# A change to a kernel

A Trainium2 kernel in raw Bass. Each change is traced through the code before it is run; then its result is given, and at the end why.

## The inputs

The reference program's inputs, by name, type and shape:

~~~text
L0_attn_x: float32 [16, 256, 256]
L0_attn_w_q_down: float32 [192, 256]
L0_attn_q_norm_w: float32 [192]
L0_attn_w_q_nope: float32 [2048, 192]
L0_attn_w_q_rope: float32 [1024, 192]
L0_attn_w_kv_down: float32 [64, 256]
L0_attn_kv_norm_w: float32 [64]
L0_attn_w_k_nope: float32 [2048, 64]
L0_attn_w_v_up: float32 [2048, 64]
L0_attn_w_k_rope: float32 [64, 256]
L0_attn_w_o: float32 [256, 2048]
L0_ffn_up_kernel: float32 [256, 1024]
L0_ffn_up_bias: float32 [1024]
L0_ffn_down_kernel: float32 [1024, 256]
L0_ffn_down_bias: float32 [256]
~~~

## The kernel

This version passes the check below. Parts that the changes do not touch are left out, as marked.

~~~python
import math
from contextlib import ExitStack
import concourse.bass as bass
from concourse import mybir
F32, F16, BF16, I32 = mybir.dt.float32, mybir.dt.float16, mybir.dt.bfloat16, mybir.dt.int32
ALU, ACT, AX = mybir.AluOpType, mybir.ActivationFunctionType, mybir.AxisListType
P = 128
B, S, HID = 16, 256, 256
NH, NOPE, ROPE, VD = 16, 128, 64, 128
QC, KVC, FF = 192, 64, 1024
HD = KVC + ROPE
QT = S // P
CT = HID // P
QB = QC - P
QUAD = 4
NQ = NH // QUAD
PAIRS = NH // 2
FT = FF // P
BLOCK = 32
DOWN = QC + KVC + ROPE
SCALE = (NOPE + ROPE) ** -0.5
LN_EPS, RMS_EPS = 1e-5, 1e-6
UP = 64.0
# ... lines 24 to 27 left out
SLOTS = [
    ([("OT", 0), ("ln1", 0)], [("QT", 6)]),
    ([("QT", 7), ("ln1x", 0)], [("OT", 1)]),
    ([("xT", 0)], []),
    ([("OT", 2)], [("D", 0)]),
    ([("D", 1)], [("OT", 3), ("scale", 0)]),
    ([], [("scale", 1), ("projA", 0)]),
    ([("KT", 0)], [("proj", 0)]),
# ... lines 36 to 39 left out
    ([("Q", 4), ("split", 0)], [("QT", 2), ("up", 2), ("gelu", 1)]),
    ([("up", 3), ("Q", 5), ("split", 1)], [("QT", 3), ("gelu", 2)]),
    ([("Q", 6), ("split", 2), ("gelu", 3)], [("QT", 4), ("split", 3)]),
    ([("Q", 7)], [("downA", 0), ("down", 0)]),
    ([("QT", 5)], []),
# ... lines 45 to 68 stand in the diff
FRONT_TASKS = ("ln1", "ln1x", "xT", "D", "scale", "KT", "cT", "Q", "QT")
BACK_TASKS = ("OT", "projA", "proj", "ln2", "x2T", "up", "gelu", "split", "downA", "down")
# ... lines 71 to 78 stand in the diff
    def __init__(self, const, pair=None):
        self.const, self.pair, self.parity = const, pair, const % 2
    def plus(self, d):
        return Batch(self.const + d, self.pair)
    def at(self, per, extra):
        v = per * self.const + extra
        return v if self.pair is None else self.pair * (2 * per) + v
    def first(self):
        return self.pair is None and self.const == 0
    def real(self):
        return self.pair is not None or 0 <= self.const < B
def part(b, slot, i):
    if slot < 0:
        b, slot = b.plus(-1), NH - 1
    jobs = []
    if b.pair is None and b.const < 0:
        return jobs
    for j in SLOTS[slot][i]:
        n = b if j in OWN else b.plus(1) if j[0] in FRONT_TASKS else b.plus(-1)
# ... lines 98 to 103 stand in the diff
def preparations(b, slot, i):
    if slot < 0:
        b, slot = b.plus(-1), NH - 1
    return PREP_SLOTS[slot][i] if b.first() else []
def wait(eng, sem, value):
    if isinstance(value, int) and value <= 0:
        return
    eng.wait_ge(sem, value)
def build(nc, x, w_q_down, q_norm_w, w_q_nope, w_q_rope, w_kv_down, kv_norm_w, w_k_nope, w_v_up,
          w_k_rope, w_o, up_kernel, up_bias, down_kernel, down_bias, rope_table, out):
    ctx = ExitStack()
    with ctx:
        def sb(name, shape, dt=F32):
            return ctx.enter_context(nc.sbuf_tensor(name, shape, dt))
        def sem(name):
            return ctx.enter_context(nc.semaphore(name))
# ... lines 120 to 122 left out
        wdT = sb("wdT", [P, CT, DOWN])
        wa_hi = sb("wa_hi", [P, NH * HD], F16)
        wa_lo = sb("wa_lo", [P, NH * HD], F16)
        wb_hh = sb("wb_hh", [P, NH * HD], F16)
        wb_lo = sb("wb_lo", [QB, NH * HD], F16)
        n_hi = sb("n_hi", [P, PAIRS, HID], F16)
        n_lo = sb("n_lo", [P, PAIRS, HID], F16)
        up_q = sb("up_q", [P, CT, FF], BF16)
        dn_q = sb("dn_q", [P, FT, HID], BF16)
        ub = sb("ub", [P, FT])
# ... lines 133 to 174 left out
        gu = [sb(f"gu{i}", [P, 2, S]) for i in range(2)]
        gv = sb("gv", [P, 2, S])
# ... lines 177 to 182 left out
        def carve(at, n, dt=F32):
# ... lines 184 to 192 left out
        wf_a = carve(0, 2048).rearrange("p (h c) -> p h c", h=NH)
        wf_b = carve(2048, 2048).rearrange("p (h c) -> p h c", h=NH)
# ... lines 195 to 197 left out
        wo_n = sb("wo_n", [P, 2, CT, 4 * VD])
# ... lines 199 to 211 left out
        qn_a, qn_b = small[:, 16:17], small[0:QB, 17:18]
        qs_a, qs_b = small[:, 18:19], small[0:QB, 19:20]
        qr_a, qr_b = small[:, 20:21], small[0:QB, 21:22]
        kvn_c = small[:, 22:23]
        kvn_r = sb("kvn_r", [P, KVC])
# ... lines 217 to 219 left out
        ident_zeroed, ident_made, ident16_made = sem("ident_zeroed"), sem("ident_made"), sem("ident16_made")
        wd_loaded, wq_loaded, wv_loaded = sem("wd_loaded"), sem("wq_loaded"), sem("wv_loaded")
        wo_loaded = [sem(f"wo_loaded{i}") for i in range(2)]
        norms_loaded, vec_loaded, rope_loaded = sem("norms_loaded"), sem("vec_loaded"), sem("rope_loaded")
        up_loaded, dn_loaded = sem("up_loaded"), sem("dn_loaded")
        consts_set = sem("consts_set")
# ... lines 226 to 232 stand in the diff
        xf_loaded = sem("xf_loaded")
        xb_loaded = sem("xb_loaded")
        ln_stats = [sem("ln1_stats"), sem("ln2_stats")]
        ln_aggr = [sem("ln1_aggr"), sem("ln2_aggr")]
        ln_eps_added = [sem("ln1_eps_added"), sem("ln2_eps_added")]
        ln_rstd = [sem("ln1_rstd"), sem("ln2_rstd")]
        xn_ready, x2n_ready = sem("xn_ready"), sem("x2n_ready")
        front_filled, front_act, front_dve = sem("front_filled"), sem("front_act"), sem("front_dve")
        back_filled, back_act, back_dve = sem("back_filled"), sem("back_act"), sem("back_dve")
        rms_eps_added, rms_ready = sem("rms_eps_added"), sem("rms_ready")
        kr_parts, kr_ready = sem("kr_parts"), sem("kr_ready")
        latents_ready, c_hi_ready, c_ready = sem("latents_ready"), sem("c_hi_ready"), sem("c_ready")
        qr_parts, qtok_ready = sem("qr_parts"), sem("qtok_ready")
        logits_ready, max_found, bias_ready = sem("logits_ready"), sem("max_found"), sem("bias_ready")
        probs_ready, probsT_ready = sem("probs_ready"), sem("probsT_ready")
        pt_hi_ready, pt_lo_ready = sem("pt_hi_ready"), sem("pt_lo_ready")
        pv_done, rinv_ready, o_ready = sem("pv_done"), sem("rinv_ready"), sem("o_ready")
        x1_ready, x1b_ready = sem("x1_ready"), sem("x1b_ready")
        gv_ready, gw_ready, gz_ready, gt_ready, g_raw, g_hi_ready, g_ready = (
# ... lines 252 to 263 stand in the diff
            return prep_banks[i % 6] if i < early else b_bank
        def before(i):
            if i < early:
                return i - 6 if i >= 6 else None
            return i - 1 if i > early else early - 1 - (early - 1 - 5) % 6
        def prep_count(i):
            return sum(j[2] == prep[i][2] for j in prep[:i + 1])
        def prep_free(pe, i):
            if before(i) is not None:
                pe.wait_ge(prep_act if prep[before(i)][2] == "act" else prep_dve, prep_count(before(i)))
        def front_bank(n, j):
            return f_bank[(NF * n.parity + FRONT.index(j)) % 2]
        def free_front(pe, n, j):
            k = FRONT.index(j) - 2
# ... lines 278 to 280 left out
            old = FRONT[k]
            if old[0] in ACT_LAST:
                pe.wait_ge(front_act, m.at(NF, FRONT.index(old) + 1))
            else:
                pe.wait_ge(front_dve, m.at(NFD, FRONT_DVE.index(old) + 1))
        def free_back(pe, n, j):
            k = BACK.index(j) - 1
            m = n if k >= 0 else n.plus(-1)
            if m.pair is None and m.const < 0:
                pe.wait_ge(prep_act, prep_count(len(prep) - 1))
                return
            old = BACK[k]
            if old[0] in ACT_LAST:
                pe.wait_ge(back_act, m.at(NBA, BACK_ACT.index(old) + 1))
            else:
                pe.wait_ge(back_dve, m.at(NBD, BACK_DVE.index(old) + 1))
        def flat(a):
            return a.rearrange("p a b -> p (a b)")
        def blocks_of(a):
            return a.rearrange("p (n e) -> p n e", e=BLOCK)
# ... lines 301 to 306 stand in the diff
        outr = out.rearrange("b (t p) c -> b p t c", p=P)
        @block.sync
        def _(sp):
            def load_front(n):
                wait(sp, xn_ready, n.at(QT, 0))
# ... lines 312 to 316 left out
            def load_back(n):
                wait(sp, x1_ready, n.at(1, 0))
# ... lines 319 to 324 left out
            sp.dma_start(wd_n[0:QB, 1, :], w_q_down[P:QC, :]).then_inc(wd_loaded, 16)
            sp.dma_start(wd_n[QB:P, 1, :], w_kv_down).then_inc(wd_loaded, 16)
            load_front(Batch(0))
# ... lines 328 to 336 left out
            sp.wait_ge(prep_filled, prep_at["rb", 1] + 1)
            sp.dma_start(w_nat.rearrange("p (m f) -> p m f", m=CT),
                         up_kernel.rearrange("(m p) f -> p m f", p=P)).then_inc(up_loaded, 16)
            load_front(Batch(1))
            sp.wait_ge(prep_filled, prep_at["upT", 3] + 1)
            sp.dma_start(w_nat.rearrange("p (m d) -> p m d", m=FT),
                         down_kernel.rearrange("(m p) d -> p m d", p=P)).then_inc(dn_loaded, 16)
            for k in (2, 3):
                sp.wait_ge(prep_filled, prep_at["wo", 2 * k - 3] + 1)
# ... lines 346 to 351 left out
            iteration(Batch(1))
            with sp.Fori(0, B // 2 - 2) as pair:
                iteration(Batch(2, pair))
                iteration(Batch(3, pair))
            for b in range(B - 2, B + 1):
                iteration(Batch(b))
            sp.wait_ge(stored, 16 * B)
        @block.gpsimd
        def _(pool):
# ... lines 361 to 365 left out
                pool.memset(ap, v).then_inc(consts_set, 1)
            def maximum(k):
                pool.wait_ge(max_asked, k + 1)
                pool.partition_all_reduce(mx[:, 2 * k + 8:2 * k + 10], mx[:, 2 * k:2 * k + 2], P,
# ... lines 370 to 376 stand in the diff
                elif kind == "blocks":
                    pool.wait_ge(blocks_ready, k + 1)
                    pool.tensor_tensor(blocks_of(w_x), blocks_of(w_T), spread(blk[:, 2, :]),
                                       ALU.mult).then_inc(x_scaled, 1)
                    pool.wait_ge(sign_ready, k + 1)
                    pool.tensor_tensor(blocks_of(w_16[:]), blocks_of(w_16[:]), spread(blk[:, 3, :]),
                                       ALU.mult).then_inc(step_ready, 1)
# ... lines 384 to 390 left out
            def task(n, j):
                kind, k = j
                if kind == "ln1" or kind == "ln2":
                    if kind == "ln2":
# ... lines 395 to 397 left out
                        pool.tensor_tensor(x1b[:], x1[:], db[:].unsqueeze(1).to_broadcast([P, QT, HID]),
                                           ALU.add).then_inc(x1b_ready, 1)
                    ln(n, int(kind == "ln2"))
                elif kind == "D":
                    pool.wait_ge(front_act, n.at(NF, FRONT.index(j) + 1))
# ... lines 403 to 405 left out
                    r = raw[:, k, QC + KVC:DOWN]
                    pool.tensor_tensor(kr[:, 0, :], r, rope[:, k, 0, :], ALU.mult).then_inc(kr_parts, 1)
                    h = ROPE // 2
                    pool.tensor_tensor(kr[:, 1, 0:h], r[:, h:ROPE], rope[:, k, 1, 0:h],
                                       ALU.mult).then_inc(kr_parts, 1)
                    pool.tensor_tensor(kr[:, 1, h:ROPE], r[:, 0:h], rope[:, k, 1, h:ROPE],
                                       ALU.mult).then_inc(kr_parts, 1)
                    pool.wait_ge(kr_parts, n.at(3 * QT, 3 * k + 3))
                    pool.tensor_tensor(kt[:, k, KVC:HD], kr[:, 0, :], kr[:, 1, :],
                                       ALU.add).then_inc(kr_ready, 1)
                elif kind == "Q":
                    pool.wait_ge(front_act, n.at(NF, FRONT.index(j) + 1))
                    q, t, hf = qtok[k % 4][:, :, KVC:HD], k % 2, ROPE // 2
                    cos, sin = rope[:, t, 0, :], rope[:, t, 1, :]
                    pool.tensor_tensor(qr[k % 2][:, 0], q, cos.unsqueeze(1).to_broadcast([P, QUAD, ROPE]),
                                       ALU.mult).then_inc(qr_parts, 1)
                    pool.tensor_tensor(qr[k % 2][:, 1, :, 0:hf], q[:, :, hf:ROPE],
                                       sin[:, 0:hf].unsqueeze(1).to_broadcast([P, QUAD, hf]),
                                       ALU.mult).then_inc(qr_parts, 1)
                    pool.tensor_tensor(qr[k % 2][:, 1, :, hf:ROPE], q[:, :, 0:hf],
                                       sin[:, hf:ROPE].unsqueeze(1).to_broadcast([P, QUAD, hf]),
                                       ALU.mult).then_inc(qr_parts, 1)
# ... lines 428 to 437 stand in the diff
                    pool.wait_ge(gw_ready, n.at(4, k + 1))
                    pool.tensor_tensor(gz[:], gw[:], u, ALU.mult).then_inc(gz_ready, 1)
# ... lines 440 to 450 stand in the diff
                        for j in preparations(b, slot, i):
                            prep_task(j)
                        for n, j in part(b, slot, i):
                            task(n, j)
            pool.wait_ge(vec_loaded, 16 * 2)
            iteration(Batch(0))
            iteration(Batch(1))
            with pool.Fori(0, B // 2 - 2) as pair:
                iteration(Batch(2, pair))
                iteration(Batch(3, pair))
            for b in range(B - 2, B + 1):
                iteration(Batch(b))
        @block.scalar
        def _(act):
            act.dma_start(qn_a, q_norm_w[0:P].unsqueeze(1)).then_inc(norms_loaded, 16)
            act.dma_start(qn_b, q_norm_w[P:QC].unsqueeze(1)).then_inc(norms_loaded, 16)
            act.dma_start(kvn_r[:], kv_norm_w.unsqueeze(0).to_broadcast([P, KVC])).then_inc(norms_loaded, 16)
            act.dma_start(kvn_c[0:KVC], kv_norm_w.unsqueeze(1)).then_inc(norms_loaded, 16)
            act.dma_start(kvn_c[KVC:P], kv_norm_w.unsqueeze(1)).then_inc(norms_loaded, 16)
            act.dma_start(rope[:], rope_table.rearrange("(t p) w c -> p t w c", p=P)).then_inc(rope_loaded, 16)
            act.dma_start(ub_n[:], up_bias.rearrange("(f p) -> f p", p=P)).then_inc(vec_loaded, 16)
            act.dma_start(db[:], down_bias.unsqueeze(0).to_broadcast([P, HID])).then_inc(vec_loaded, 16)
            act.wait_ge(ident_made, 1)
# ... lines 474 to 483 stand in the diff
                    ins = act.activation(woT[:, k % 2].rearrange("p h c -> p (h c)"), src[:], ACT.Copy)
                elif kind == "n":
                    if k == 0:
                        act.wait_ge(norms_loaded, 16 * 5)
                    ins = act.activation(nf[:, 2 * k:2 * k + 2, :].rearrange("p j c -> p (j c)"), src[:],
                                         ACT.Copy, scale=kvn_c)
                elif kind in ("upT", "dnT"):
                    ins = act.activation(w_T[:, 512 * k:512 * (k + 1)], src[:], ACT.Copy)
                elif kind == "upB":
                    ins = act.activation(up_q[:, k, :], src[:].bitcast(BF16), ACT.Copy)
                else:
                    ins = act.activation(dn_q[:, 4 * k:4 * k + 4, :].rearrange("p f d -> p (f d)"),
                                         src[:].bitcast(BF16), ACT.Copy)
                ins.then_inc(prep_act, 1)
            def prep_task(j):
# ... lines 499 to 504 stand in the diff
                        act.wait_ge(prep_filled, prep_at["upB", CT - 1] + 1)
                    act.activation(w_16[:], w_T, ACT.Sign).then_inc(sign_ready, 1)
                    act.wait_ge(x_scaled, k + 1)
                    act.activation(w_x, w_x, ACT.Abs).then_inc(x_abs, 1)
            def task(n, j):
                kind, k = j
                if kind in ("xT", "D", "KT", "cT", "Q", "QT"):
                    src = front_bank(n, j)
                    act.wait_ge(front_filled, n.at(NF, FRONT.index(j) + 1))
                    if kind == "xT":
                        act.activation(xT[:], src[:].rearrange("p (m s) -> p m s", m=CT),
                                       ACT.Copy).then_inc(front_act, 1)
                    elif kind == "D":
                        act.activation(sq[:, k, 0:QC], src[:, 0:QC], ACT.Square, scale=QC ** -0.5,
                                       accum_out=ssq[:, k, 0:1])
                        act.activation(sq[:, k, QC:QC + KVC], src[:, QC:QC + KVC], ACT.Square, scale=KVC ** -0.5,
                                       accum_out=ssq[:, k, 1:2])
                        act.activation(raw[:, k, :], src[:, 0:DOWN], ACT.Copy).then_inc(front_act, 1)
                    elif kind == "KT":
                        act.activation(k_hi[n.parity][:], src[:, 0:S], ACT.Copy,
                                       scale=UP).then_inc(front_act, 1)
                    elif kind == "cT":
                        act.activation(ca_hi[:], src[:, 0:S], ACT.Copy, scale=UP)
                        act.activation(cb[0:QB, :], src[0:QB, S:2 * S], ACT.Copy,
                                       scale=UP).then_inc(front_act, 1)
                    elif kind == "Q":
                        act.activation(qtok[k % 4][:].rearrange("p h c -> p (h c)"), src[:],
                                       ACT.Copy).then_inc(front_act, 1)
                    else:
                        g, t = k // 2, k % 2
                        act.activation(q_hi[n.parity][:, QUAD * g:QUAD * g + QUAD, tok(t)],
                                       src[:].rearrange("p (h s) -> p h s", h=QUAD),
                                       ACT.Copy, scale=1.0 / UP).then_inc(front_act, 1)
                elif kind in ("OT", "x2T", "up"):
                    act.wait_ge(back_filled, n.at(NB_, BACK.index(j) + 1))
                    if kind == "OT":
                        t, half = k % 2, k // 2
                        act.activation(ot_hi[:, 4 * half:4 * half + 4, tok(t)],
                                       b_bank[:].rearrange("p (j s) -> p j s", j=4),
                                       ACT.Copy, scale=1.0 / PLIFT).then_inc(back_act, 1)
                    elif kind == "x2T":
                        act.activation(x2_hi[:], b_bank[:].rearrange("p (m s) -> p m s", m=CT), ACT.Copy,
                                       scale=UP).then_inc(back_act, 1)
                    else:
                        if k >= 2:
                            act.wait_ge(g_ready, n.at(4, k - 1))
                        for i in range(2):
                            last = act.activation(gu[k % 2][:, i, :], b_bank[:, S * i:S * (i + 1)],
# ... lines 553 to 558 stand in the diff
                    act.activation(gt[:], gz[:], ACT.Tanh, scale=GELU_C * GELU_A).then_inc(gt_ready, 1)
            def exps(n, h):
                act.wait_ge(bias_ready, n.at(NH, h + 1))
                wait(act, probsT_ready, n.at(NH, h - 1))
                for t in range(QT):
                    last = act.activation(pr[h % 2][:, t, :], l_bank[h % 2][:, S * t:S * (t + 1)], ACT.Exp,
                                          scale=inv_s, bias=ebias[:, h % 2, t:t + 1],
                                          accum_out=rsum[:, h, t:t + 1])
                last.then_inc(probs_ready, 1)
            def pt_high(n, h):
                act.wait_ge(probsT_ready, n.at(NH, h + 1))
                wait(act, pv_done, n.at(NH, h - 1))
                act.activation(pt_hi[h % 2][:].rearrange("p k s -> p (k s)"), t_bank[h % 2][:],
                               ACT.Copy, scale=PLIFT).then_inc(pt_hi_ready, 1)
            def split_high(g):
                cols = slice(512 * g, 512 * (g + 1))
                if g == 0:
                    act.wait_ge(w_scaled, 1)
                act.activation(wa_hi[:, cols], flat(wf_a)[:, cols], ACT.Copy, scale=s_w)
# ... lines 578 to 592 stand in the diff
                for n, j in part(b, slot, i):
                    task(n, j)
            def iteration(b):
                for slot in range(NH):
                    if head(b, slot - 1):
# ... lines 598 to 602 left out
            iteration(Batch(0))
            iteration(Batch(1))
            with act.Fori(0, B // 2 - 2) as pair:
                iteration(Batch(2, pair))
                iteration(Batch(3, pair))
            for b in range(B - 2, B + 1):
                iteration(Batch(b))
        @block.vector
        def _(dve):
            steps = [0]
            def step(ins):
                steps[0] += 1
                ins.then_inc(prep_step, 1)
                dve.wait_ge(prep_step, steps[0])
            def low(dst, src, high, factor):
                return dve.scalar_tensor_tensor(out=dst, in0=src, scalar=factor, in1=high, op0=ALU.mult,
                                                op1=ALU.subtract)
            def over_partitions(k):
                step(dve.tensor_scalar(mx[:, 2 * k:2 * k + 2], mx[:, 2 * k:2 * k + 2], 1e-30, None, ALU.max))
                dve.sem_inc(max_asked, 1)
# ... lines 623 to 626 left out
            def scale_of(m, s, inv, top):
                power(m)
                step(dve.reciprocal(s, m))
                step(dve.tensor_scalar(s, s, top, None, ALU.mult))
                step(dve.tensor_scalar(inv, m, 1.0 / top, None, ALU.mult))
            step(dve.memset(mx[:], 0.0))
            dve.wait_ge(wd_loaded, 16 * 4)
            step(dve.tensor_reduce(mx[0:ROPE, 0:1], wd_n[0:ROPE, 2, :], AX.X, ALU.max,
                                   apply_absolute_value=True))
            m, _m = over_partitions(0)
            scale_of(m, small[:, 32:33], inv_kr, 1.0)
# ... lines 638 to 667 stand in the diff
                m, m2 = over_partitions(1)
                step(dve.tensor_tensor(m, m, m2, ALU.max))
                scale_of(m, s_w, inv_s, WMAX)
                step(dve.tensor_scalar(inv_s, inv_s, 1.0 / UP, None, ALU.mult))
                dve.sem_inc(w_scaled, 1)
            def split_low(g):
                cols = slice(512 * g, 512 * (g + 1))
                dve.wait_ge(w_high, g + 1)
                low(wb_lo[:, cols], flat(wf_b)[0:QB, cols], wb_hh[0:QB, cols], s_w[0:QB])
# ... lines 677 to 683 stand in the diff
                        dve.wait_ge(step_ready, k)
                    step(dve.tensor_reduce(amax, blocks_of(w_T), AX.X, ALU.max, apply_absolute_value=True))
                    if k == 0:
                        step(dve.tensor_reduce(mx[:, 4:5], amax, AX.X, ALU.max))
                    step(dve.tensor_scalar(sc, amax, 1e-30, None, ALU.max))
                    power(sc)
                    step(dve.tensor_scalar(sc, sc, 0.25, None, ALU.mult))
                    step(dve.reciprocal(inv, sc))
                    step(dve.tensor_scalar(half, sc, 0.5, None, ALU.mult))
                    dve.sem_inc(blocks_ready, 1)
                elif kind == "levels":
                    if k % 3 == 0:
                        dve.wait_ge(x_abs, k // 3 + 1)
                        step(dve.tensor_scalar(w_c, w_x, 5.0, 2.0, ALU.is_ge, ALU.mult))
                        mids = (3.5, 2.5)
                    elif k % 3 == 1:
                        step(dve.tensor_scalar(w_c, w_c, 2.0, None, ALU.mult))
# ... lines 701 to 706 left out
                elif kind == "values":
                    dve.wait_ge(step_ready, k + 1)
                    dve.tensor_tensor(w_16[:], w_16[:], w_c, ALU.mult).then_inc(quantised, 1)
                elif kind == "bound":
                    dve.wait_ge(prep_act, prep_count(prep_at["ub", 0]))
                    step(dve.tensor_reduce(mx[:, 5:6], ub[:], AX.X, ALU.max, apply_absolute_value=True))
                    m, m2 = over_partitions(2)
                    step(dve.tensor_scalar(m, m, 2 * 1.5 * HID, None, ALU.mult))
# ... lines 715 to 718 left out
                elif kind == "nscale":
                    dve.wait_ge(prep_act, prep_count(prep_at["n", 3]))
# ... lines 721 to 727 left out
            def ln(n, which, src):
                for t in range(QT):
                    dve.bn_stats(st[:, which, t, :], src[:, t, :]).then_inc(ln_stats[which], 1)
# ... lines 731 to 734 left out
            def ln_apply(n, which, src, dst, ready):
                dve.wait_ge(ln_rstd[which], n.at(1, 1))
                for t in range(QT):
                    dve.tensor_scalar(dst[:, t, :], src[:, t, :], mv[:, which, t, 0:1],
                                      rstd[:, which, t:t + 1], ALU.subtract, ALU.mult).then_inc(ready, 1)
            def task(n, j):
# ... lines 741 to 746 left out
                elif kind in ("KT", "cT", "QT"):
                    dve.wait_ge(front_act, n.at(NF, FRONT.index(j) + 1))
                    src = front_bank(n, j)
                    if kind == "KT":
                        low(k_lo[n.parity][:], src[:, 0:S], k_hi[n.parity][:], UP).then_inc(front_dve, 1)
                    elif kind == "cT":
                        low(cb[QB:P, :], src[0:QB, S:2 * S], cb[0:QB, :], UP)
                        low(ca_lo[:], src[:, 0:S], ca_hi[:], UP).then_inc(front_dve, 1)
# ... lines 755 to 760 left out
                elif kind == "scale":
# ... lines 762 to 764 left out
                    dve.tensor_scalar(kt[:, k, 0:KVC], raw[:, k, QC:QC + KVC], rms[:, k, 1:2], None,
                                      ALU.mult).then_inc(latents_ready, 1)
                    dve.wait_ge(latents_ready, n.at(QT, k + 1))
                    dve.tensor_scalar(c_hi[n.parity][:, k, :], kt[:, k, 0:KVC], UP, None,
                                      ALU.mult).then_inc(c_hi_ready, 1)
# ... lines 770 to 772 left out
                elif kind == "OT":
                    t, half = k % 2, k // 2
                    dve.wait_ge(back_act, n.at(NBA, BACK_ACT.index(j) + 1))
                    hs = slice(4 * half, 4 * half + 4)
                    low(ot_lo[:, hs, tok(t)], b_bank[:].rearrange("p (j s) -> p j s", j=4),
                        ot_hi[:, hs, tok(t)], 1.0 / PLIFT).then_inc(back_dve, 1)
                elif kind == "proj":
                    dve.wait_ge(back_filled, n.at(NB_, BACK.index(j) + 1))
# ... lines 781 to 785 left out
                    dve.sem_inc(back_dve, 1)
# ... lines 787 to 789 left out
                elif kind == "x2T":
                    dve.wait_ge(back_act, n.at(NBA, BACK_ACT.index(j) + 1))
                    low(x2_lo[:], b_bank[:].rearrange("p (m s) -> p m s", m=CT), x2_hi[:],
                        UP).then_inc(back_dve, 1)
                elif kind == "split":
                    dve.wait_ge(gt_ready, n.at(4, k + 1))
                    dve.scalar_tensor_tensor(out=gt[:], in0=gt[:], scalar=1.0, in1=gu[k % 2][:],
                                             op0=ALU.add, op1=ALU.mult).then_inc(g_raw, 1)
                    dve.wait_ge(g_raw, n.at(4, k + 1))
                    dve.tensor_scalar(g_hi[:, 2 * k:2 * k + 2, :], gt[:], s_g, None,
                                      ALU.mult).then_inc(g_hi_ready, 1)
# ... lines 801 to 803 left out
                elif kind == "down":
                    dve.wait_ge(back_filled, n.at(NB_, BACK.index(j) + 1))
                    dve.wait_ge(x1b_ready, n.at(1, 1))
                    wait(dve, stored, n.at(16, 0))
                    dve.scalar_tensor_tensor(out=ob[:], in0=b_bank[:].rearrange("p (t c) -> p t c", t=QT),
                                             scalar=inv_g, in1=x1b[:], op0=ALU.mult,
                                             op1=ALU.add).then_inc(ob_ready, 1)
                    dve.wait_ge(ob_ready, n.at(1, 1))
                    dve.sem_inc(back_dve, 1)
            def maxes(n, h):
# ... lines 814 to 817 left out
                dve.tensor_scalar(ebias[:, h % 2, :], nmax[:, h % 2, :], inv_s, None, ALU.mult).then_inc(bias_ready, 1)
# ... lines 819 to 822 left out
            def normalise(n, g):
                hs = slice(QUAD * g, QUAD * g + QUAD)
                dve.wait_ge(pv_done, n.at(NH, QUAD * g + QUAD))
                if g == 0 and not n.first():
                    dve.wait_ge(back_filled, n.at(NB_, 4 - NB_))
                dve.reciprocal(rinv[:, hs, :], rsum[:, hs, :]).then_inc(rinv_ready, 1)
                dve.wait_ge(rinv_ready, n.at(NQ, g + 1))
                dve.tensor_tensor(otok[:, :, hs, :].rearrange("p t h c -> p h t c"),
# ... lines 831 to 845 stand in the diff
                for n, j in part(b, slot, i):
                    task(n, j)
            def iteration(b):
                for slot in range(NH):
# ... lines 850 to 858 left out
            iteration(Batch(0))
            iteration(Batch(1))
            with dve.Fori(0, B // 2 - 2) as pair:
                iteration(Batch(2, pair))
                iteration(Batch(3, pair))
            for b in range(B - 2, B + 1):
                iteration(Batch(b))
        @block.tensor
        def _(pe):
            def pairs(out_, terms):
                for i, (a, b) in enumerate(terms):
# ... lines 870 to 873 left out
            def prepare(kind, k):
                i = prep_at[kind, k]
                prep_free(pe, i)
                dst = prep_bank(i)
                if kind == "wd":
                    if k == 0:
                        pe.wait_ge(wd_loaded, 16 * 4)
                        pe.wait_ge(kr_scaled, 1)
# ... lines 882 to 884 left out
                elif kind in ("ma", "mb"):
                    pe.wait_ge(wq_loaded, 16 * 3)
                    rows, cols = (P, slice(0, P)) if kind == "ma" else (QB, slice(P, QC))
# ... lines 888 to 890 left out
                elif kind in ("ra", "rb"):
                    rows, cols = (P, slice(0, P)) if kind == "ra" else (QB, slice(P, QC))
# ... lines 893 to 904 left out
                elif kind == "n":
                    pe.wait_ge(prep_act, prep_count(prep_at["wo", 2 * k + 1]))
# ... lines 907 to 938 left out
                last.then_inc(prep_filled, 1)
            def job(n, j):
                kind, k = j
                if j in FRONT:
                    free_front(pe, n, j)
                    dst = front_bank(n, j)
# ... lines 945 to 962 left out
                    elif kind == "Q":
                        g, t = k // 2, k % 2
                        if k == 0:
                            pe.wait_ge(front_dve, n.at(NFD, FRONT_DVE.index(("cT", 0)) + 1))
                        if n.first() and t == 0:
                            pe.wait_ge(w_split, g + 1)
# ... lines 969 to 979 left out
                else:
# ... lines 981 to 984 left out
                    if kind == "OT":
                        t, half = k % 2, k // 2
                        if t == 0:
                            pe.wait_ge(o_ready, n.at(NQ, 2 * half + 2))
# ... lines 989 to 1017 left out
                    if kind not in ("projA", "downA"):
                        last.then_inc(back_filled, 1)
            def logits(n, h):
                if h % QUAD == 0:
                    pe.wait_ge(front_dve, n.at(NFD, FRONT_DVE.index(("QT", 2 * (h // QUAD) + 1)) + 1))
                wait(pe, probs_ready, n.at(NH, h - 1))
# ... lines 1024 to 1029 left out
            def transpose_probs(n, h):
                pe.wait_ge(probs_ready, n.at(NH, h + 1))
                wait(pe, pt_lo_ready, n.at(NH, h - 1))
# ... lines 1033 to 1037 left out
            def values(n, h):
# ... lines 1039 to 1041 left out
                if h % QUAD == 0:
                    wait(pe, o_ready, n.at(NQ, h // QUAD))
                p = n.parity
                for t in range(QT):
                    at = KVC * (2 * (h % QUAD) + t)
                    last = pairs(o_bank[:, at:at + KVC],
# ... lines 1048 to 1070 stand in the diff
                        values(*head(b, slot - 3))
                    if head(b, slot):
                        logits(*head(b, slot))
                    jobs(b, slot, 0)
# ... lines 1075 to 1077 left out
            iteration(Batch(0))
            iteration(Batch(1))
            with pe.Fori(0, B // 2 - 2) as pair:
                iteration(Batch(2, pair))
                iteration(Batch(3, pair))
            for b in range(B - 2, B + 1):
                iteration(Batch(b))
# ... lines 1085 to 1111 left out
~~~

## The check

Each version is built for the chip and then run in the instruction-level simulator with its race detector on. The run must end, and the outputs must be finite and agree with the reference within bounds. A version can fail by a data race, a semaphore race, a deadlock, NaN or inf, wrong values, a read of memory that it has not written, or a refusal by the build. The simulator fills memory that was never written with NaN and refuses most reads of bytes that still belong to an earlier tile.

## Change 1, to the kernel above

~~~diff
--- before.py
+++ after.py
@@ -45,24 +45,33 @@
 ]
 OWN = (("QT", 6), ("QT", 7))
 PREP_SLOTS = [
-    ([("upT", 0)], [("upT", 1)]),
-    ([("upT", 2)], [("upT", 3)]),
-    ([("blocks", 0), ("wo", 0)], [("abs", 0), ("wo", 1)]),
-    ([("n", 0)], [("wo", 2)]),
-    ([("wo", 3), ("levels", 0)], [("n", 1)]),
-    ([("wo", 4), ("levels", 1)], [("wo", 5)]),
-    ([("n", 2), ("levels", 2)], [("wo", 6)]),
-    ([("wo", 7), ("values", 0)], [("n", 3)]),
-    ([("upB", 0)], [("upB", 1), ("bound", 0)]),
-    ([("dnT", 0)], [("dnT", 1)]),
-    ([("dnT", 2)], [("dnT", 3)]),
-    ([("blocks", 1)], [("abs", 1), ("nscale", 0)]),
-    ([("levels", 3)], []),
-    ([("levels", 4)], []),
-    ([("levels", 5)], [("values", 1)]),
+    ([("values", 0)], [("upB", 0)]),
+    ([("upB", 1)], [("dnT", 0)]),
+    ([("dnT", 1)], [("dnT", 2)]),
+    ([("dnT", 3)], [("blocks", 1)]),
+    ([("wo", 0), ("abs", 1)], [("wo", 1)]),
+    ([("n", 0), ("levels", 3)], [("wo", 2)]),
+    ([("wo", 3)], [("n", 1), ("levels", 4)]),
+    ([("wo", 4)], [("wo", 5)]),
+    ([("n", 2), ("levels", 5)], [("wo", 6)]),
+    ([("wo", 7)], [("n", 3), ("values", 1)]),
     ([("dnB", 0)], [("dnB", 1)]),
+    ([("bound", 0)], []),
+    ([("nscale", 0)], []),
+    ([], []),
+    ([], []),
+    ([], []),
 ]
-PREP_ROLES = ("upT", "wo", "n", "upB", "dnT", "dnB")
+PROLOGUE = [
+    ("wd", 0), ("wd", 1), "front", "front", "front", "front", "front",
+    ("ma", 0), ("ma", 1), ("mb", 0), ("mb", 1), ("ra", 0), ("ra", 1), ("rb", 0), ("rb", 1),
+    "front", "front", ("ub", 0), "front", "front", ("wscale", 0),
+    ("upT", 0), ("upT", 1), ("upT", 2), ("upT", 3), ("wsplit", 0), ("wsplit", 1), ("blocks", 0),
+    ("abs", 0), "front", "front", ("wsplit", 2), "front", ("levels", 0), "front", ("wsplit", 3), "front",
+    "front", ("levels", 1), "front", "front", "front", ("levels", 2), "front", "front", "front", "front",
+    "front",
+]
+PREP_ROLES = ("wd", "ma", "mb", "ra", "rb", "ub", "upT", "wo", "n", "upB", "dnT", "dnB")
 FRONT = [j for s in SLOTS for part in s for j in part
          if j[0] in ("xT", "D", "KT", "cT", "Q", "QT") and j not in OWN] + list(OWN)
 BACK = [j for s in SLOTS for part in s for j in part if j[0] in ("OT", "proj", "x2T", "up", "down")]
@@ -71,8 +80,6 @@
 ACT_LAST = ("xT", "D", "Q", "up")
 FRONT_DVE = [j for j in FRONT if j[0] not in ACT_LAST]
 BACK_ACT = [j for j in BACK if j[0] not in ("proj", "down")]
-_front = [j for s in SLOTS for part in s for j in part if j[0] in FRONT_TASKS and j not in OWN]
-FIRST, THEN = _front[:_front.index(("KT", 0))], _front[_front.index(("KT", 0)):]
 BACK_DVE = [j for j in BACK if j[0] not in ACT_LAST]
 NF, NFD, NB_, NBA, NBD = len(FRONT), len(FRONT_DVE), len(BACK), len(BACK_ACT), len(BACK_DVE)
 class Batch:
@@ -98,6 +105,10 @@
         if n.real():
             jobs.append((n, j))
     return jobs
+def prologue():
+    front = iter([j for slot in SLOTS for part in slot for j in part
+                  if j[0] in FRONT_TASKS and j not in OWN])
+    return [(Batch(0), next(front)) if j == "front" else (None, j) for j in PROLOGUE]
 def head(b, h):
     n, h = (b, h) if h >= 0 else (b.plus(-1), h + NH)
     return (n, h) if n.real() else None
@@ -226,7 +237,8 @@
         prep_filled, prep_act, prep_dve = sem("prep_filled"), sem("prep_act"), sem("prep_dve")
         prep_step = sem("prep_step")
         max_asked, max_given = sem("max_asked"), sem("max_given")
-        kr_scaled, w_scaled, w_high, w_split = (sem(n) for n in ("kr_scaled", "w_scaled", "w_high", "w_split"))
+        kr_scaled, norms_scaled, w_scaled, w_high, w_split = (
+            sem(n) for n in ("kr_scaled", "norms_scaled", "w_scaled", "w_high", "w_split"))
         blocks_ready, x_scaled, x_abs, sign_ready, step_ready, quantised, n_split, g_scaled = (
             sem(n) for n in ("blocks_ready", "x_scaled", "x_abs", "sign_ready", "step_ready", "quantised",
                              "n_split", "g_scaled"))
@@ -252,12 +264,10 @@
             sem(n) for n in ("gv_ready", "gw_ready", "gz_ready", "gt_ready", "g_raw", "g_hi_ready", "g_ready"))
         ob_ready, stored = sem("ob_ready"), sem("stored")
         block = ctx.enter_context(nc.Block())
-        prep = ([("wd", k, "act") for k in range(CT)] + [("ma", k, "dve") for k in range(2)]
-                + [("mb", k, "dve") for k in range(2)] + [("ra", k, "dve") for k in range(2)]
-                + [("rb", k, "dve") for k in range(2)] + [("ub", 0, "act")])
+        prep = [j for j in PROLOGUE if j[0] in PREP_ROLES]
         early = len(prep)
-        prep += [(kind, k, "act") for slot in PREP_SLOTS for part in slot for kind, k in part
-                 if kind in PREP_ROLES]
+        prep += [j for slot in PREP_SLOTS for part in slot for j in part if j[0] in PREP_ROLES]
+        prep = [(kind, k, "dve" if kind in ("ma", "mb") else "act") for kind, k in prep]
         prep_at = {(j[0], j[1]): i for i, j in enumerate(prep)}
         prep_banks = [bank[i] for i in (0, 1, 2, 3, 4, 7)]
         def prep_bank(i):
@@ -301,6 +311,12 @@
         def spread(v):
             return v.unsqueeze(2).to_broadcast([P, 2048 // BLOCK, BLOCK])
         s_w = small[:, 33:34]
+        def run_prologue(task, prep_task):
+            for n, j in prologue():
+                if n:
+                    task(n, j)
+                else:
+                    prep_task(j)
         def tok(t):
             return slice(t * P, (t + 1) * P)
         xr = x.rearrange("b (t p) c -> b p t c", p=P)
@@ -370,7 +386,9 @@
                                           bass.bass_isa.ReduceOp.max).then_inc(max_given, 1)
             def prep_task(j):
                 kind, k = j
-                if kind == "bound":
+                if kind == "wscale":
+                    maximum(1)
+                elif kind == "bound":
                     maximum(2)
                 elif kind == "nscale":
                     maximum(3)
@@ -428,10 +446,8 @@
                     pool.wait_ge(qr_parts, n.at(24, 3 * k + 3))
                     pool.tensor_tensor(q, qr[k % 2][:, 0], qr[k % 2][:, 1], ALU.add).then_inc(qtok_ready, 1)
                 elif kind == "up":
-                    pool.wait_ge(back_act, n.at(NBA, BACK_ACT.index(j) + 1))
                     wait(pool, gt_ready, n.at(4, k))
                     u = gu[k % 2][:]
-                    pool.tensor_tensor(gv[:], u, u, ALU.mult).then_inc(gv_ready, 1)
                     pool.wait_ge(gv_ready, n.at(4, k + 1))
                     pool.tensor_tensor(gw[:], gv[:], gelu_k[:].unsqueeze(1).to_broadcast([P, 2, S]),
                                        ALU.add).then_inc(gw_ready, 1)
@@ -440,11 +456,7 @@
             maximum(0)
             pool.wait_ge(consts_set, 4)
             pool.wait_ge(rope_loaded, 16)
-            for j in FIRST:
-                task(Batch(0), j)
-            maximum(1)
-            for j in THEN:
-                task(Batch(0), j)
+            run_prologue(task, prep_task)
             def iteration(b):
                 for slot in range(NH):
                     for i in range(2):
@@ -474,10 +486,17 @@
             act.activation(ident16[:], ident[:], ACT.Copy).then_inc(ident16_made, 1)
             def read_out(kind, k):
                 i = prep_at[kind, k]
+                if prep[i][2] != "act":
+                    return
                 act.wait_ge(prep_filled, i + 1)
                 src = prep_bank(i)
                 if kind == "wd":
                     ins = act.activation(wdT[:, k, :], src[:, 0:DOWN], ACT.Copy)
+                elif kind in ("ra", "rb"):
+                    rows, s, dst = (P, qr_a, wf_a) if kind == "ra" else (QB, qr_b, wf_b)
+                    act.wait_ge(norms_scaled, 1)
+                    ins = act.activation(dst[0:rows, 8 * k:8 * k + 8, KVC:HD],
+                                         src[0:rows].rearrange("p (h c) -> p h c", h=8), ACT.Copy, scale=s)
                 elif kind == "ub":
                     ins = act.activation(ub[:], src[:, 0:FT], ACT.Copy)
                 elif kind == "wo":
@@ -499,6 +518,8 @@
                 kind, k = j
                 if kind in PREP_ROLES:
                     read_out(kind, k)
+                elif kind == "wsplit":
+                    split_high(k)
                 elif kind == "abs":
                     act.wait_ge(prep_act, prep_count(prep_at["upT" if k == 0 else "dnT", 3]))
                     if k:
@@ -553,6 +574,9 @@
                                                   ACT.Identity, scale=1.0 / UP,
                                                   bias=ub[:, 2 * k + i:2 * k + i + 1])
                         last.then_inc(back_act, 1)
+                        act.wait_ge(back_act, n.at(NBA, BACK_ACT.index(j) + 1))
+                        wait(act, gw_ready, n.at(4, k))
+                        act.activation(gv[:], gu[k % 2][:], ACT.Square).then_inc(gv_ready, 1)
                 elif kind == "gelu":
                     act.wait_ge(gz_ready, n.at(4, k + 1))
                     wait(act, g_ready, n.at(4, k))
@@ -578,15 +602,7 @@
                 act.activation(wb_hh[0:QB, cols], flat(wf_b)[0:QB, cols], ACT.Copy, scale=s_w[0:QB])
                 act.activation(wb_hh[QB:P, cols], flat(wf_b)[0:QB, cols], ACT.Copy,
                                scale=s_w[0:QB]).then_inc(w_high, 1)
-            for k in range(CT):
-                read_out("wd", k)
-            for j in FIRST:
-                task(Batch(0), j)
-            for g in range(NQ):
-                split_high(g)
-            read_out("ub", 0)
-            for j in THEN:
-                task(Batch(0), j)
+            run_prologue(task, prep_task)
             def tasks(b, slot, i):
                 for j in preparations(b, slot, i):
                     prep_task(j)
@@ -638,30 +654,25 @@
             step(dve.tensor_scalar(wd_n[0:ROPE, 2, :], wd_n[0:ROPE, 2, :], small[0:ROPE, 32:33], None,
                                    ALU.mult))
             dve.sem_inc(kr_scaled, 1)
-            def products():
+            def scale_norms():
                 dve.wait_ge(norms_loaded, 16 * 5)
                 for q, s, r in ((qn_a, qs_a, qr_a), (qn_b, qs_b, qr_b)):
                     step(dve.tensor_scalar(s, q, SCALE, None, ALU.mult))
                     step(dve.tensor_scalar(r, s, inv_kr[0:q.shape[0]], None, ALU.mult))
-                for i, (kind, k, who) in enumerate(prep):
-                    if who != "dve":
-                        continue
-                    dve.wait_ge(prep_filled, i + 1)
-                    src = prep_bank(i)
-                    hs = slice(8 * k, 8 * k + 8)
-                    if kind in ("ma", "mb"):
-                        rows, s, dst = (P, qs_a, wf_a) if kind == "ma" else (QB, qs_b, wf_b)
-                        ins = dve.scalar_tensor_tensor(
-                            out=dst[0:rows, hs, 0:KVC], in0=src[0:rows].rearrange("p (h c) -> p h c", h=8),
-                            scalar=s, in1=kvn_r[0:rows].unsqueeze(1).to_broadcast([rows, 8, KVC]),
-                            op0=ALU.mult, op1=ALU.mult)
-                    else:
-                        rows, s, dst = (P, qr_a, wf_a) if kind == "ra" else (QB, qr_b, wf_b)
-                        ins = dve.tensor_scalar(dst[0:rows, hs, KVC:HD],
-                                                src[0:rows].rearrange("p (h c) -> p h c", h=8), s, None,
-                                                ALU.mult)
-                    ins.then_inc(prep_dve, 1)
-                dve.wait_ge(prep_dve, 8)
+                dve.sem_inc(norms_scaled, 1)
+            def product(kind, k):
+                i = prep_at[kind, k]
+                dve.wait_ge(prep_filled, i + 1)
+                src = prep_bank(i)
+                hs = slice(8 * k, 8 * k + 8)
+                rows, s, dst = (P, qs_a, wf_a) if kind == "ma" else (QB, qs_b, wf_b)
+                dve.scalar_tensor_tensor(
+                    out=dst[0:rows, hs, 0:KVC], in0=src[0:rows].rearrange("p (h c) -> p h c", h=8),
+                    scalar=s, in1=kvn_r[0:rows].unsqueeze(1).to_broadcast([rows, 8, KVC]),
+                    op0=ALU.mult, op1=ALU.mult).then_inc(prep_dve, 1)
+            def scale_weights():
+                dve.wait_ge(prep_dve, prep_count(prep_at["mb", 1]))
+                dve.wait_ge(prep_act, prep_count(prep_at["rb", 1]))
                 step(dve.tensor_reduce(mx[:, 2:3], flat(wf_a), AX.X, ALU.max, apply_absolute_value=True))
                 step(dve.tensor_reduce(mx[0:QB, 3:4], flat(wf_b)[0:QB], AX.X, ALU.max,
                                        apply_absolute_value=True))
@@ -677,7 +688,15 @@
                 low(wa_lo[:, cols], flat(wf_a)[:, cols], wa_hi[:, cols], s_w).then_inc(w_split, 1)
             def prep_task(j):
                 kind, k = j
-                if kind == "blocks":
+                if kind in ("ma", "mb"):
+                    if j == ("ma", 0):
+                        scale_norms()
+                    product(kind, k)
+                elif kind == "wscale":
+                    scale_weights()
+                elif kind == "wsplit":
+                    split_low(k)
+                elif kind == "blocks":
                     amax, sc, inv, half = (blk[:, i, :] for i in range(4))
                     dve.wait_ge(prep_act, prep_count(prep_at["upT" if k == 0 else "dnT", 3]))
                     if k:
@@ -831,15 +850,7 @@
                                   o_bank[:].rearrange("p (h t c) -> p h t c", h=QUAD, t=QT),
                                   rinv[:, hs, :].unsqueeze(3).to_broadcast([P, QUAD, QT, KVC]),
                                   ALU.mult).then_inc(o_ready, 1)
-            for j in (("ln1", 0), ("ln1x", 0)):
-                task(Batch(0), j)
-            products()
-            for j in FIRST[2:]:
-                task(Batch(0), j)
-            for g in range(NQ):
-                split_low(g)
-            for j in THEN:
-                task(Batch(0), j)
+            run_prologue(task, prep_task)
             def tasks(b, slot, i):
                 for j in preparations(b, slot, i):
                     prep_task(j)
@@ -1048,23 +1059,18 @@
                                  [(w[h % 2][:, k, tok(t)], c[p][:, k, :]) for k in range(QT)
                                   for w, c in ((pt_hi, c_hi), (pt_hi, c_lo), (pt_lo, c_hi))])
                 last.then_inc(pv_done, 1)
-            for k in range(CT):
-                prepare("wd", k)
-            for j in FRONT[:3]:
-                job(Batch(0), j)
-            for kind in ("ma", "mb", "ra", "rb"):
-                for k in range(2):
-                    prepare(kind, k)
-            prepare("ub", 0)
-            for j in FRONT[3:-len(OWN)]:
-                job(Batch(0), j)
+            def prep_task(j):
+                if j[0] in PREP_ROLES:
+                    prepare(*j)
+            def task(n, j):
+                if j in FRONT + BACK or j[0] in ("projA", "downA"):
+                    job(n, j)
+            run_prologue(task, prep_task)
             def jobs(b, slot, i):
-                for kind, k in preparations(b, slot, i):
-                    if kind in PREP_ROLES:
-                        prepare(kind, k)
+                for j in preparations(b, slot, i):
+                    prep_task(j)
                 for n, j in part(b, slot, i):
-                    if j in FRONT + BACK or j[0] in ("projA", "downA"):
-                        job(n, j)
+                    task(n, j)
             def iteration(b):
                 for slot in range(NH):
                     if head(b, slot - 3):
~~~

### Trace

1. Hunks in order.
 - PREP_SLOTS loses upT, blocks 0, abs 0 and levels 0 to 2. A PROLOGUE list takes them, along with wd, ma to rb, ub, wscale and wsplit. FIRST/THEN disappear.
 - `prologue()` and `run_prologue` are new, as is the semaphore `norms_scaled`.
 - `prep` is derived from PROLOGUE, and only ma/mb remain "dve". This alters `early`, the bank rotation and the counts.
 - Pool: `maximum(1)` becomes task wscale, and the square into `gv` leaves Pool.
 - ACT: it reads out ra/rb into `wf_a`/`wf_b`, runs wsplit, and writes `gv` by Square.
 - DVE: `products` is split into `scale_norms`, `product` and `scale_weights`.
 - PE: it runs the shared prologue.

2. Does the iterator give exactly the number of "front" entries? By row, PROLOGUE has 5, then 4 (total 9), then 5 (14), then 1+3+4 (22), then 1: 23. The tasks are ln1, ln1x, xT, D 0-1, scale 0-1, KT, cT, Q 0-7 and QT 0-5, with QT 6-7 in OWN: 23. There is no StopIteration and none is dropped. `"front"[0]` is "f", so the filter with PREP_ROLES skips it. `if n:` sees a Batch without `__len__`, hence true.

3. Bank rotation. The order is wd 0-1 (i=0,1), ma 2,3, mb 4,5, ra 6,7, rb 8,9, ub 10, upT 11-14, so early=15. `before(15)` = 14-(9%6) = 11, which is upT 0 with 11%6=5, or bank[7]. The old value was 10-5 = 5, also bank[7]. The formula still lands on the same bank, the one the old version treated as b_bank.

4. Can PE overwrite an early bank before it is read? i=6 and 7 wait on wd (prep_act 1, 2). i=8, 9, 10 and 11 wait on ma 0, ma 1, mb 0 and mb 1 (prep_dve 1 to 4). i=12, 13 and 14 wait on ra 0, ra 1 and rb 0 (prep_act 3, 4, 5). `prep_count` compares the third field, which is "act" for ra/rb now, and `read_out` increments prep_act. upT 1-3 remain in banks 0-2 when attention begins. `logits` first waits for front_dve of QT 1, DVE did that after front_act, and ACT issues QT 1 after the upT readouts. The Trainium skill (PSUM) calls the ScalarE queue strict FIFO, and those readouts also precede w_high in the chain that Q needs. Banks are handed over in order.

5. Who writes the operands of ACT's ra/rb copies? `scale=s` is qr_a [128,1] or qr_b [64,1], written by DVE `step`s; then `dve.sem_inc(norms_scaled, 1)` follows, and ACT waits for 1. The input is PSUM and the output SBUF, which is legal for ScalarE. The columns KVC:HD are disjoint from DVE's 0:KVC. The reduce over `flat(wf_a)` waits prep_dve 4 and prep_act count(rb 1)=2+2+2=6. Both writers are covered.

6. Does the prologue deadlock? DVE reaches ma 0 after D 1, and PE wrote xT and D without needing ma. ACT waits at ra 0 on norms_scaled, which DVE gives at ma 0. ACT's prior D readouts do not need DVE's products. PE rb 0 needs ma 0 read: DVE is there. wscale: DVE asks max 2, and Pool gets there after its D work plus scale and KT/cT, for which its printed task has no branch. w_scaled then frees ACT's wsplit 0. upT needs up_loaded, whose DMA waits only for rb 1 filled. These arrows all point forward.

7. Q's wait for splits: Q k needs w_split k//2+1. wsplit 0-1 precede front number 10, wsplit 2 precedes number 12, and wsplit 3 precedes number 14. With KT 8, cT 9 and four Q plus two QT in slots 7-10, Q 4 is number 16. DVE issues each split before it can block on a front task that needs it.

8. Quantisation chain. blocks 0: DVE waits prep_act through upT 3, then blocks_ready 1. Pool writes w_x (x_scaled 1) and waits sign_ready 1; ACT's abs 0 gives the sign before waiting x_scaled, so there is no cycle. levels 0 waits x_abs 1; values 0 in slot 0 waits step_ready 1. upB 0 and upB 1 follow, then dnT, blocks 1 in slot 3, abs 1 in slot 4 (waits upB filled), levels 3, 4 and 5 in slots 5, 6 and 8, values 1 in slot 9 and dnB in slot 10. Order is preserved.

9. Max requests: wscale 1, bound 2 in slot 11, nscale 3 in slot 12, which match `max_asked, k + 1` in order on both engines. bound reads mx[:,4:5] from blocks 0. The n tasks follow wo 2k and 2k+1: n 0 after wo 1, n 1 after wo 3, n 2 after wo 5, n 3 after wo 7. woT reuse is held because ACT's wait for prep_filled of wo 2 passes n 0.

10. SP: the dn load waits upT 3 filled, after PE read w_nat. The later wo loads wait wo 1 (slot 4) and wo 3 (slot 6), while wo 4 is slot 7. Nothing PE needs before then sits behind them in the printed lines.

11. Scratch aliasing: upT writes `w_T`, blocks writes `w_x` and levels writes `w_c` while wsplit still reads `wf_a = carve(0, 2048)` and `wf_b = carve(2048, 2048)`. Formerly, wf was dead by then. The offsets of w_T, w_x and w_c are in left-out lines. w_nat was already reloaded on rb 1 filled by PE alone, with wf being written, so w_nat is apart from wf. For the others the printed lines neither show nor exclude an overlap, so this stays a risk.

12. `gv` on ACT. WAR: `wait(act, gw_ready, n.at(4, k))`. For batch 0, k=0 the value is 0 and is skipped; k=1 waits 1; a loop batch Batch(1,pair) with k=2 waits 8*pair+6; batch 15, k=3 waits 63. Each means the previous add has read gv. RAW of gu: ACT waits its own back_act for this up. Pool dropped back_act, but gv_ready comes after that wait, so its read of `u` is ordered. gu reuse waits g_ready, whose split follows gelu on ACT, after the Square.

13. Does ACT's new wait on Pool make a cycle? At up k it needs Pool's up k-1, which needs gt_ready 4n+k-1, or gelu k-2. up 2 is followed at once by gelu 1, so gelu 0 came before it; gelu 1 precedes up 3. up 0 needs the former batch's up 3 and its gelu 2. Pool's reuse of gw is held by gt_ready, since gz's reader follows. No loop closes.

14. First back job: free_back waits prep_act for all of `prep`, whose last entry dnB 1 is "act". It is in iteration 0, before any OT.

15. Weighing: no printed line yields a race, a cycle or a bad count. The riskiest new access is the ACT copy of upT into w_T, whose offset is unseen, before wsplit reads wf. Among printed accesses the riskiest is ACT's overwrite of gv, closed by `wait(act, gw_ready, n.at(4, k))`. The forecast is a pass; a data race through overlapping scratch would be the first failure if there is one.

Verdict before the run: it passes the check (chance of passing: 72 in 100).

### Result

The version passed the check.

## Why change 1 passed

A near version deadlocked:

~~~text
DeadlockException: Deadlock detected!
simulate(): machine quiescent with 29 timeline(s) still parked — deadlock:
  core 0 I-1152: parked on SemWait { wait: SyncWait { sync_type: semaphore, id: 162, ant_name: Some("bias_ready"), wait_mode: sem_ge_imm, wait_value: Some(13), wait_reg: None }, receive_overhead_ns: 4 }
  core 0 I-2776: parked on SemWait { wait: SyncWait { sync_type: semaphore, id: 119, ant_name: Some("max_given"), wait_mode: sem_ge_imm, wait_value: Some(4), wait_reg: None }, receive_overhead_ns: 7 }
[cut]
~~~

From that version to this one:

~~~diff
--- before.py
+++ after.py
@@ -57,6 +57,6 @@
     ([("wo", 7)], [("n", 3), ("values", 1)]),
     ([("dnB", 0)], [("dnB", 1)]),
+    ([("bound", 0)], []),
     ([("nscale", 0)], []),
-    ([("bound", 0)], []),
     ([], []),
     ([], []),
~~~

Four maximum requests share the counters `max_asked` and `max_given`. DVE raises the request by one whatever `k` is (`dve.sem_inc(max_asked, 1)`), while Pool waits for an absolute value, `pool.wait_ge(max_asked, k + 1)`. The requests must therefore run in the order 0, 1, 2, 3. That rule comes from the code.

Here `maximum(0)` precedes the prologue, `wscale` is 1, `("bound", 0)` follows `dnB` and is 2, and `("nscale", 0)` comes one slot later and is 3. Each wait then meets the count just reached.

The near version puts `("nscale", 0)` first. By the code, DVE raises `max_asked` only from 2 to 3, and Pool's `maximum(3)` waits for 4. DVE cannot go on to the request of `bound`, because it waits for the answer to `nscale`. The message shows a wait on `max_given` for 4, which fits DVE's wait for the answer to `nscale`. The wait on `bias_ready` for 13 is likely ACT's `exps` of head 12, starved by the stopped DVE. The Pool wait is not in the printed part of the message, so the pair is read from the code.

The new square is also ordered: `wait(act, gw_ready, n.at(4, k))` protects `gv` before it is overwritten.

The trace in hindsight. The forecast was right. Step 9 decided it: it matched wscale, bound and nscale as requests 1, 2 and 3 against `max_asked, k + 1` on both engines, though it did not say that the reversed order would hang. Step 7's place for Q 4 and step 13's place for gelu 0 rest on partly left-out slots, and step 6's `up_loaded` wait on left-out lines. Step 11's doubt over the offsets of `w_T`, `w_x` and `w_c` is settled for the simulator: its race detector found no conflict with `wf_a` or `wf_b`. A chip run of this version is not run.

To carry over. When tasks that share a counting semaphore are moved in a schedule, and one side adds one per request while the other waits for an absolute `k + 1`, check that the requests still run in the order of `k`.
